# A change to a kernel

A Trainium2 kernel in raw Bass. Each change is traced through the code before it is run; then its result is given, and at the end why.

## The inputs

From the reference program:

~~~python
kernel_name = 'mk_gps_d2_gnn_r32_20c6ea'
~~~

The reference program's inputs, by name, type and shape:

~~~text
x: float32 [3125, 256]
src: int32 [50000]
dst: int32 [50000]
L0_gnn_W1l: float32 [256, 256]
L0_gnn_b1l: float32 [256]
L0_gnn_W1r: float32 [256, 256]
L0_gnn_W2l: float32 [256, 256]
L0_gnn_b2l: float32 [256]
L0_gnn_W2r: float32 [256, 256]
L0_gnn_W3l: float32 [256, 256]
L0_gnn_b3l: float32 [256]
L0_gnn_W3r: float32 [256, 256]
L0_mix_Wqkv: float32 [256, 768]
L0_mix_Wout: float32 [256, 256]
L0_mix_gamma: float32 [256]
L0_ffn_attention_mask: float32 [8, 1, 1, 128]
L0_ffn_wr: float32 [256, 1]
L0_ffn_br: float32 [1]
L0_ffn_w1: float32 [256, 1024]
L0_ffn_b1: float32 [1024]
L0_ffn_w2: float32 [1024, 256]
L0_ffn_b2: float32 [256]
L1_gnn_W: float32 [256, 256]
L1_gnn_att_src: float32 [4, 64]
L1_gnn_att_dst: float32 [4, 64]
L1_gnn_bias: float32 [256]
L1_mix_w_qkv: float32 [256, 768]
L1_mix_b_qkv: float32 [768]
L1_mix_kln_g: float32 [32]
L1_mix_kln_b: float32 [32]
L1_mix_vln_g: float32 [32]
L1_mix_vln_b: float32 [32]
L1_mix_w1: float32 [256, 256]
L1_mix_b1: float32 [256]
L1_mix_w2: float32 [256, 256]
L1_mix_b2: float32 [256]
L1_ffn_sW1: float32 [256, 256]
L1_ffn_sb1: float32 [256]
L1_ffn_sW2: float32 [256, 128]
L1_ffn_sb2: float32 [128]
L1_ffn_sW3: float32 [128, 256]
L1_ffn_sb3: float32 [256]
L1_ffn_eW1: float32 [4, 256, 128]
L1_ffn_eb1: float32 [4, 128]
L1_ffn_eW2: float32 [4, 128, 64]
L1_ffn_eb2: float32 [4, 64]
L1_ffn_eW3: float32 [4, 64, 256]
L1_ffn_eb3: float32 [4, 256]
L1_ffn_gW: float32 [256, 4]
L1_ffn_gb: float32 [4]
~~~

## The kernel

This version passes the check below. Parts that the changes do not touch are left out, as marked.

~~~python
from contextlib import ExitStack
import concourse.bass as bass
from concourse import mybir
F32 = mybir.dt.float32
F16 = mybir.dt.float16
I32 = mybir.dt.int32
BF16 = mybir.dt.bfloat16
ALU = mybir.AluOpType
ACT = mybir.ActivationFunctionType
AX = mybir.AxisListType
N, D, E = 3125, 256, 50000
P = 125
NB = N // P
KC = D // 128
ET = 128
NT = -(-E // ET)
U = 4
NG = -(-NT // U)
SLOTS = 28
AHEAD = SLOTS // U
TURNS = NG // AHEAD
GW = 260
GR = 264
HALF = N // 2
EPS = 1e-5
H1 = 4 * D
HC = H1 // 128
TB = 4
TOK = TB * P
CHOSEN = max(1, N // 2) - 1
ds = bass.ds
def build(nc, I, out):
    with ExitStack() as ctx:
        def sb(name, shape, dt=F32):
            return ctx.enter_context(nc.sbuf_tensor(name, shape, dt))
        def sem(name):
            return ctx.enter_context(nc.semaphore(name))
        bigk = sb("bigk", [128, NB * D])
        bigv = sb("bigv", [128, NB * D])
        bigx = sb("bigx", [128, NB * D])
        bigq = sb("bigq", [128, NB * D])
        ho = sb("ho", [128, D])
        iota = sb("iota", [128, P])
        boff = sb("boff", [128, NB])
        dcol = sb("dcol", [128, NB])
        G = sb("G", [128, SLOTS, GR])
        oh = sb("oh", [128, U, P])
        ident = sb("ident", [128, 128])
        eps = sb("eps", [128, 1])
        ones = sb("ones", [1, P])
        zrow = sb("zrow", [1, 512], BF16)
        idx = sb("idx", [128, NG * U], I32)
        turns = sb("turns", [1, 5], I32)
        dstf = sb("dstf", [128, NG * U])
        qrun = sb("qrun", [1, 2, NB + 1], I32)
        st = sb("st", [128, 2, D])
        rT = sb("rT", [128, 2, KC * 128])
# ... lines 58 to 74 left out
        ty = sb("ty", [P, D])
        xs = sb("xs", [P, D])
        x1s = sb("x1s", [P, D])
        xls = sb("xls", [P, D])
        lst = sb("lst", [P, 2, 10])
        wr = sb("wr", [128, KC])
        wrr = sb("wrr", [128, KC, P])
        br = sb("br", [P, 1])
        b1c = sb("b1c", [128, HC])
        b2r = sb("b2r", [1, D])
        wcol = sb("wcol", [P, NB])
        cnt = sb("cnt", [P, NB, 4])
        sel = sb("sel", [P, NB])
        tril = sb("tril", [P, P])
        triu = sb("triu", [P, P])
        bl = sb("bl", [1, 3, D])
        ed = sb("ed", [128, U, 8])
        rs8 = sb("rs8", [P, 8])
        actw = sb("actw", [P, 1])
        tabh = sb("tabh", [P, NB, 3, 8], BF16)
        wA = sb("wA", [128, 11 * KC * D])
        wB = sb("wB", [128, 2 * KC * H1])
        PS = ctx.enter_context(nc.psum_tensor("PS", [128, 8, 512], F32))
        B = [PS[:, k, :] for k in range(8)]
        psH, psHM, psO = B[1:4]
        psQK, psV = B[4], B[5]
        psC, psA = B[6], B[7]
        tab = [nc.dram_tensor(f"tab{k}", [N, D], F32, kind="Internal").ap() for k in range(3)]
        gtab = nc.dram_tensor("gtab", [N, GR], F32, kind="Internal").ap()
        drow = nc.dram_tensor("drow", [4 * 128, ET], F16, kind="Internal").ap()
# ... lines 105 to 109 left out
        def blk(t, b):
            return t[:, ds(b, 1), :].rearrange("p a d -> p (a d)")
# ... lines 112 to 116 left out
        def part(buf, at, *shape):
            n = 1
            for k in shape:
                n *= k
            v = buf[:, at:at + n]
            names = "abc"[:len(shape)]
            return v.rearrange(f"p ({' '.join(names)}) -> p {' '.join(names)}", **dict(zip(names, shape)))
# ... lines 124 to 161 left out
        def take(*shape):
            nonlocal at
            n = 1
            for k in shape:
                n *= k
            at += n
            return part(wB, at - n, *shape)
        sW1, sW2, sW3 = take(KC, D), take(KC, 128), take(1, D)
        eW1, eW2, eW3 = take(4, KC, 128), take(4, 64), take(4, D)
        gW, sb1, sb2, eb1, eb2 = take(KC, 4), take(KC), take(1), take(4), take(4)
        gT = bigq[:, 0:KC * TOK].rearrange("p (m n) -> p m n", m=KC)
        ffh = [bigq[:, k * TOK:(k + 1) * TOK] for k in range(11)]
        wh = bigq[:, 1024:1024 + 2 * U * GW].rearrange("p (u d) -> p u d", u=2 * U)
        ohT = bigq[0:P, 3200:3712].bitcast(BF16).rearrange("p (k e) -> p k e", k=2)
        dr = bigq[0:P, 3712:3712 + AHEAD * U * ET // 2].bitcast(F16).rearrange("p (k e) -> p k e", k=AHEAD)
        rows = bigk[:, 0:2 * 4 * ET].rearrange("p (a c e) -> p a c e", a=2, c=4)
        rowsi = bigk[:, 1024:2048].bitcast(I32).rearrange("p (a c e) -> p a c e", a=2, c=4)
        red = bigk[:, 2048:2048 + 40]
        redi = bigk[:, 2096:2104].bitcast(I32)
        rowsh = bigk[:, 2200:2200 + 4 * ET // 2].bitcast(F16).rearrange("p (c e) -> p c e", c=4)
        wst = bigv[:, 3200:3200 + 6 * KC * D].rearrange("p (m c d) -> p m c d", m=6, c=KC)
        s_edges = sem("s_edges")
        s_x = [sem(f"s_xin{g}") for g in range(5)]
        s_sage_w = sem("s_sage_w")
        s_consts = sem("s_consts")
        s_pad = sem("s_pad")
        s_edge_rows = sem("s_edge_rows")
        s_edgeT = sem("s_edgeT")
        s_edgeT_out = sem("s_edgeT_out")
        s_wT = sem("s_wT")
        s_wT_out = sem("s_wT_out")
        s_tile_ends = sem("s_tile_ends")
        s_tile_endsT = sem("s_tile_endsT")
        s_runs_step = sem("s_runs_step")
        s_runs = sem("s_runs")
        s_stats = sem("s_stats")
        s_moments = sem("s_moments")
        s_rstd = sem("s_rstd")
        s_dev = sem("s_dev")
        s_normed = sem("s_normed")
        s_table0 = sem("s_table0")
        s_iota = sem("s_iota")
        LAYERS = range(3)
        s_slots = [[sem(f"s_slots{h}_{k}") for k in range(AHEAD)] for h in range(2)]
        s_row_half = sem("s_row_half")
        s_row_kept = sem("s_row_kept")
        s_dst_row = sem("s_dst_row")
        s_es_stored = sem("s_es_stored")
        s_taken = sem("s_taken")
        s_landed = [sem(f"s_landed{k}") for k in range(4)]
        s_free = [sem(f"s_free{k}") for k in range(4)]
        s_onehot = [sem(f"s_onehot{k}") for k in range(4)]
        s_summed = [sem(f"s_summed{k}") for k in range(4)]
        s_sum = sem("s_sum")
        s_mean = sem("s_mean")
# ... lines 217 to 308 left out
        def group_range(eng, b):
            return [eng.value_load(qrun[0:1, k, ds(b, 1)], min_val=k, max_val=NB * NG) for k in range(2)]
        def layer(eng, body):
            for b in range(3):
                body(b, True, b > 0, b > 1, False)
            with eng.Fori(3, NB) as b:
                body(b, True, True, True, True)
            for k in range(3):
                body(NB + k, False, k < 1, k < 2, True)
        def rows_of(b):
            return PS[0:P, ds(3 + b % 2, 1), :].rearrange("p a n -> p (a n)")
        def sums_of(L, b):
            return PS[0:P, ds((L * NB + b) % 2, 1), 0:D + 1].rearrange("p a n -> p (a n)")
        def kv_of(b):
            return PS[0:P, ds(4 + b % 2, 1), :].rearrange("p a n -> p (a n)")
        def stream(eng, begin, step, end, late=None):
            def body(b, first, last):
                q0, q1 = [eng.value_load(qrun[0:1, 0, ds(b + k, 1)], min_val=0, max_val=NB * NG) for k in range(2)]
                begin(b)
                with eng.If(q1 > q0):
                    with eng.Fori(q0, q1) as q:
                        step(b, q, b, q + 1)
                if late and not first:
                    late(b - 1)
                step(b, q1, None if last else b + 1, q1)
                end(b)
            body(0, True, False)
            with eng.Fori(1, NB - 1) as b:
                body(b, False, False)
            body(NB - 1, False, True)
            if late:
                late(NB - 1)
        def ring(q, u):
            return ds(q % AHEAD * U + u, 1)
        @block.sync
        def _(sp):
            sp.wait_ge(s_pad, 2)
            for a, e in enumerate((I["src"], I["dst"])):
                sp.dma_start(rowsi[:, a, 0:full, :], e[0:full * 128 * ET].rearrange("(c p e) -> p c e", p=128, e=ET)).then_inc(s_edges, 16)
                sp.dma_start(rowsi[0:rest, a, full, :], e[full * 128 * ET:(E // ET) * ET].rearrange("(p e) -> p e", e=ET)).then_inc(s_edges, 16)
                sp.dma_start(rowsi[rest:rest + 1, a, full, 0:tail], e[(E // ET) * ET:E].rearrange("(p e) -> p e", p=1)).then_inc(s_edges, 16)
            for g in range(5):
                sp.dma_start(xin[0:P, 5 * g:5 * g + 5, :], I["x"].rearrange("(b p) d -> p b d", p=P)[:, 5 * g:5 * g + 5, :]).then_inc(s_x[g], 16)
            for k in range(3):
                sp.dma_start(wst[:, k, :, :], I[f"L0_gnn_W{k+1}l"].rearrange("(c p) d -> p c d", p=128)).then_inc(s_sage_w, 16)
                sp.dma_start(wst[:, 3 + k, :, :], I[f"L0_gnn_W{k+1}r"].rearrange("(c p) d -> p c d", p=128)).then_inc(s_sage_w, 16)
                sp.dma_start(bl[:, k, :], I[f"L0_gnn_b{k+1}l"].rearrange("(a d) -> a d", a=1)).then_inc(s_sage_w, 16)
            sp.dma_start(Wqkv[:, :, :], I["L0_mix_Wqkv"].rearrange("(c p) d -> p c d", p=128)).then_inc(s_mix_w, 16)
            sp.dma_start(Wout[:, :, :], I["L0_mix_Wout"].rearrange("(c p) d -> p c d", p=128)).then_inc(s_mix_w, 16)
            sp.dma_start(gamma[:, :], I["L0_mix_gamma"].rearrange("(a d) -> a d", a=1).broadcast_to((P, D))).then_inc(s_mix_w, 16)
            sp.dma_start(wr[:, :], I["L0_ffn_wr"].rearrange("(c p) o -> p (c o)", p=128), allow_slow_non_contiguous=True).then_inc(s_mix_w, 16)
            sp.dma_start(br[:, :], I["L0_ffn_br"].rearrange("(a d) -> a d", a=1).broadcast_to((P, 1))).then_inc(s_mix_w, 16)
            sp.dma_start(w1[:, :, :], I["L0_ffn_w1"].rearrange("(c p) d -> p c d", p=128)).then_inc(s_ffn_w, 16)
            sp.dma_start(w2[:, :, :], I["L0_ffn_w2"].rearrange("(c p) d -> p c d", p=128)).then_inc(s_ffn_w, 16)
            sp.dma_start(b1c[:, :], I["L0_ffn_b1"].rearrange("(c p) -> p c", p=128), allow_slow_non_contiguous=True).then_inc(s_ffn_w, 16)
            sp.dma_start(b2r[:, :], I["L0_ffn_b2"].rearrange("(a d) -> a d", a=1)).then_inc(s_ffn_w, 16)
# ... lines 365 to 393 left out
            for a, n in enumerate(("g", "b")):
                for k, t in enumerate(("kln", "vln")):
                    sp.dma_start(gbk[:, a, k * D:(k + 1) * D].rearrange("p (h e) -> p h e", h=8),
                                 I[f"L1_mix_{t}_{n}"].rearrange("(a b e) -> a b e", a=1, b=1).broadcast_to((P, 8, 32))).then_inc(s_biases, 16)
            bs = I["L1_mix_b_qkv"].rearrange("(a h t e) -> t a h e", a=1, t=3, e=32)
            for t in range(3):
# ... lines 400 to 503 left out
        def _(dve):
# ... lines 505 to 548 left out
            dve.wait_ge(s_runs_step, 3)
            dve.tensor_reduce(fl[:, 0:1], gt[:, 0:NG - 1], AX.X, ALU.max).then_inc(s_runs_step, 1)
            dve.tensor_tensor(le, gmin.rearrange("p (b g) -> p b g", b=1).broadcast_to((1, NB, NG)), iota[0:1, 0:NB].rearrange("p (b g) -> p b g", g=1).broadcast_to((1, NB, NG)), ALU.is_le).then_inc(s_runs_step, 1)
            dve.wait_ge(s_runs_step, 5)
            dve.tensor_reduce(qs, le, AX.X, ALU.add).then_inc(s_runs_step, 1)
            dve.tensor_scalar(qg, iota[0:1, 0:NB], float(NG - 1), float(NG), ALU.mult, ALU.add).then_inc(s_runs_step, 1)
            dve.wait_ge(s_runs_step, 7)
            dve.tensor_scalar(qs, qs, 1.0, None, ALU.max).then_inc(s_runs_step, 1)
            dve.wait_ge(s_runs_step, 8)
            dve.tensor_tensor(qg, qg, qs, ALU.subtract).then_inc(s_runs_step, 1)
            dve.wait_ge(s_runs_step, 9)
            dve.scalar_tensor_tensor(out=qs, in0=qg, scalar=fl[:, 0:1], in1=qs, op0=ALU.mult, op1=ALU.add).then_inc(s_runs_step, 1)
            dve.memset(qrun[:, 0, 0:1], 0).then_inc(s_runs_step, 1)
            dve.wait_ge(s_runs_step, 11)
            dve.tensor_copy(qrun[:, 1, 0:NB], qs).then_inc(s_runs, 1)
            dve.tensor_scalar(qg, qs, -1.0, None, ALU.add).then_inc(s_runs_step, 1)
            dve.wait_ge(s_runs_step, 12)
            dve.tensor_copy(qrun[:, 0, 1:NB + 1], qg).then_inc(s_runs, 1)
            tf = bigk[0:1, 3404:3409]
            dve.tensor_scalar(tf[:, 0:1], fl[:, 0:1], float((NB - 1) * NG), float(NG), ALU.mult, ALU.add).then_inc(s_runs_step, 1)
            for k in range(3):
                dve.tensor_scalar(tf[:, k + 1:k + 2], fl[:, 0:1], float((k + 1) * (NB - 1) * TURNS), float((k + 1) * TURNS), ALU.mult, ALU.add).then_inc(s_runs_step, 1)
# ... lines 571 to 580 left out
            for g in range(5):
                dve.wait_ge(s_dev, g + 1)
                dve.reciprocal(mv[0:P, 5 * g:5 * g + 5, 2], mv[0:P, 5 * g:5 * g + 5, 2]).then_inc(s_rstd, 1)
                dve.wait_ge(s_rstd, g + 1)
                for b in range(5 * g, 5 * g + 5):
                    dve.tensor_scalar(h[0:P, b, :], xin[0:P, b, :], mv[0:P, b, 0:1], mv[0:P, b, 2:3], ALU.subtract, ALU.mult).then_inc(s_normed, 1)
            for k in range(6):
                dve.wait_ge(s_wT, k + 1)
                W = (WlT if k < 3 else WrT)[:, k % 3, :, :]
                dve.tensor_copy(W, B[6 + k % 2][:, :].rearrange("p (c o) -> p c o", c=KC)).then_inc(s_wT_out, 1)
            dve.memset(rm[:, :], -3.0e38).then_inc(s_q_softmax, 1)
            dve.sem_inc(s_ln1, 1)
            dve.wait_ge(s_mix_w, 5 * 16)
            for c in range(KC):
                dve.tensor_copy(wrr[:, c, :], wr[:, c:c + 1].broadcast_to((128, P))).then_inc(s_router_w, 1)
            def ln_stats(src, k, n):
                dve.bn_stats(lst[:, k, 0:6], src).then_inc(s_ln1, 1)
                dve.wait_ge(s_ln1, n + 1)
                dve.nop(nofuse=True)
                dve.bn_aggr(lst[:, k, 6:8], lst[:, k, 0:6]).then_inc(s_ln1, 1)
                return n + 2
            for L in LAYERS:
                if L == 1:
# ... lines 604 to 606 left out
                    for c in range(KC):
                        dve.tensor_scalar(dg[:, c, :], ident[:, :], kmx[:, c:c + 1], None, ALU.mult).then_inc(s_kmax, 1)
                    dve.wait_ge(s_kmax_rows, 1)
                    dve.tensor_copy(kmb[:, :], psA[0:P, 0:D]).then_inc(s_kmax, 1)
                    dve.wait_ge(s_kmax, 4)
                if L == 2:
                    dve.wait_ge(s_context, NB + 2)
                    dve.reciprocal(dn[:, :], psC[:, D:D + KC]).then_inc(s_ctx_w, 1)
                    dve.wait_ge(s_ctx_w, 1)
                    dve.tensor_scalar(dn[:, :], dn[:, :], 32.0 ** -0.5, None, ALU.mult).then_inc(s_ctx_w, 1)
                    dve.wait_ge(s_ctx_w, 2)
                    for c in range(KC):
# ... lines 619 to 624 left out
                def one_hots(b, q):
                    for u in range(U):
                        dve.wait_ge(s_summed[L], (q + b) * (U - 1) + max(u, 1))
                        dve.tensor_scalar(oh[:, u, :], iota[:, :], boff[:, ds(b, 1)], dstf[:, ds(q % NG * U + u, 1)], ALU.add, ALU.is_equal).then_inc(s_onehot[L], 1)
                def mean(b):
                    g = L * NB + b
                    S = sums_of(L, b)
                    dve.wait_ge(s_sum, g + 1)
                    dve.tensor_scalar(rdeg[0:P, 0:1], S[:, D:D + 1], 1.0, None, ALU.max).then_inc(s_mean, 1)
                    dve.wait_ge(s_mean, g * 3 + 5)
                    dve.reciprocal(rdeg[0:P, 1:2], rdeg[0:P, 0:1]).then_inc(s_mean, 1)
                    dve.wait_ge(s_mean, g * 3 + 6)
                    dve.tensor_scalar(st[0:P, 1, :], S[:, 0:D], rdeg[0:P, 1:2], None, ALU.mult).then_inc(s_mean, 1)
# ... lines 638 to 673 left out
                def follow_q(b):
                    n = b * 6 + 1
                    dve.wait_ge(s_q_exp, b + 1)
                    dve.tensor_reduce(qst[:, 1, :], heads(qsm[:, :]), AX.X, ALU.add).then_inc(s_q_softmax, 1)
                    dve.wait_ge(s_q_softmax, n + 4)
                    dve.reciprocal(qst[:, 2, :], qst[:, 1, :]).then_inc(s_q_softmax, 1)
                    dve.wait_ge(s_q_softmax, n + 5)
                    dve.tensor_tensor(heads(blk(q_all, b)), heads(qsm[:, :]), qst[:, 2, :].rearrange("p (h e) -> p h e", e=1).broadcast_to((P, 8, 32)), ALU.mult).then_inc(s_q_softmax, 1)
                def body(b, sums, rows_, after, later):
                    if sums:
                        q0, q1 = group_range(dve, b)
                        one_hots(b, q0)
                    if rows_:
                        mean(b - 1)
                        if L == 1:
                            dve.wait_ge(s_context, b)
                            dve.tensor_tensor(ek[:, :], blk(k_all, b - 1), kmb[:, :], ALU.subtract).then_inc(s_k_shifted, 1)
                    if after and L < 2:
                        follow(b - 2)
                    if sums:
                        with dve.If(q1 > q0 + 1):
                            with dve.Fori(q0 + 1, q1) as q:
                                one_hots(b, q)
                    if after and L == 0:
                        follow_q(b - 2)
                    if after and L == 2:
                        follow(b - 2)
# ... lines 701 to 755 left out
            def normed(b):
                dve.wait_ge(s_kv_dev, b * 2 + 1)
                dve.tensor_reduce(ss[:, 0:16], groups(sq, 16), AX.X, ALU.add).then_inc(s_kv_normed, 1)
                dve.wait_ge(s_kv_dev, b * 2 + 2)
                dve.reciprocal(ss[:, 16:32], ss[:, 16:32]).then_inc(s_kv_normed, 1)
                dve.wait_ge(s_kv_normed, b * 3 + 6)
                dve.wait_ge(s_kv_added, b + 1)
                dve.tensor_tensor(groups(kvn, 16), groups(kv_of(b), 16), ss[:, 16:32].rearrange("p (g e) -> p g e", e=1).broadcast_to((P, 16, 32)), ALU.mult).then_inc(s_kv_normed, 1)
# ... lines 764 to 797 left out
            dve.wait_ge(s_fold, 16)
            dve.tensor_tensor(tab8[:, :, 0:4], top, gx, ALU.subtract).then_inc(s_fold, 1)
            dve.scalar_tensor_tensor(out=tab8[:, :, 4:8], in0=top, scalar=0.2, in1=gx, op0=ALU.mult, op1=ALU.subtract).then_inc(s_fold, 1)
            dve.wait_ge(s_fold, 17)
            dve.tensor_tensor(wself, wself, gx, ALU.subtract).then_inc(s_fold, 1)
            dve.wait_ge(s_self_w, 2)
            for k in range(3):
                dve.tensor_copy(tabh[:, :, k, :], tab8 if k == 0 else tabr).then_inc(s_fold, 1)
                if k < 2:
                    dve.wait_ge(s_fold, 21 + 2 * k)
                    dve.tensor_tensor(tabr, tab8 if k == 0 else tabr, tabh[:, :, k, :], ALU.subtract).then_inc(s_fold, 1)
                    dve.wait_ge(s_fold, 22 + 2 * k)
            def mix(g, blocks):
                for k in range(blocks):
                    if k == 0:
                        dve.wait_ge(s_mix_out, g + 1)
                    dve.tensor_tensor(blk(x1_all, g * TB + k), blk(x1_all, g * TB + k), B[4 + k][0:P, 0:D], ALU.add).then_inc(s_mix_added, 1)
# ... lines 815 to 819 left out
            def masks(b, q):
                n = q + b
                dve.wait_ge(s_landed[3], q + 1)
                dve.tensor_scalar(ohT[:, ds(n % 2, 1), :].rearrange("p a e -> p (a e)"), dr[:, ds(q % AHEAD, 1), :].rearrange("p a e -> p (a e)"),
                                  dcol[0:P, ds(b, 1)], None, ALU.is_equal).then_inc(s_onehotT, 1)
            def weights(b, q):
                n = q + b
                X = PS[:, ds(4 + n % 2, 1), 0:24 * U].rearrange("p a (u k h) -> p (a u) h k", u=U, k=3)
                dve.wait_ge(s_spread, n + 1)
                dve.tensor_reduce(ed[:, :, :], X, AX.X, ALU.add).then_inc(s_edge_w, 1)
                dve.wait_ge(s_edge_w, n * 4 + 1)
                dve.tensor_tensor(ed[:, :, :], ed[:, :, :], G[:, ds(q % AHEAD * U, U), D:GR], ALU.mult).then_inc(s_edge_w, 1)
                dve.wait_ge(s_edge_w, n * 4 + 2)
                dve.tensor_tensor(wh[:, ds(n % 2 * U, U), D:GW], ed[:, :, 0:4], ed[:, :, 4:8], ALU.max).then_inc(s_edge_w, 1)
            def edges(b, q, nb, nq):
                n = q + b
                if nb is not None:
                    masks(nb, nq)
                for u in range(U):
                    dve.wait_ge(s_summed[3], n * U + u + 1)
                    dve.tensor_scalar(oh[:, u, :], iota[:, :], boff[:, ds(b, 1)], dstf[:, ds(q % NG * U + u, 1)], ALU.add, ALU.is_equal).then_inc(s_onehot[3], 1)
                w = wh[:, ds(n % 2 * U, U), :]
                dve.wait_ge(s_edge_w, n * 4 + 3)
                dve.tensor_tensor(w[:, :, 0:D].rearrange("p u (h f) -> p u h f", h=4), G[:, ds(q % AHEAD * U, U), 0:D].rearrange("p u (h f) -> p u h f", h=4),
                                  w[:, :, D:GW].rearrange("p u (h f) -> p u h f", f=1).broadcast_to((128, U, 4, 64)), ALU.mult).then_inc(s_edge_w, 1)
                if nb is not None:
                    weights(nb, nq)
            heads4 = lambda t: t.rearrange("p (h f) -> p h f", h=4)
            wide4 = lambda t: t.rearrange("p (h f) -> p h f", f=1).broadcast_to((P, 4, 64))
            def finish(b):
                n = b * 7 + 11
                dve.wait_ge(s_gat, n)
                ws = blk(wself, b)
                S = PS[0:P, ds(b % 2, 1), :].rearrange("p a n -> p (a n)")
                dve.wait_ge(s_own_in, (3 * NB + b + 1) * 16)
                dve.tensor_tensor(heads4(ty[:, :]), heads4(st[0:P, 0, :]), wide4(ws), ALU.mult).then_inc(s_gat, 1)
                dve.wait_ge(s_sum, 3 * NB + b + 1)
                dve.tensor_tensor(rs8[:, 0:4], S[:, D:GW], ws, ALU.add).then_inc(s_gat, 1)
                dve.wait_ge(s_gat, n + 2)
                dve.reciprocal(rs8[:, 4:8], rs8[:, 0:4]).then_inc(s_gat, 1)
                dve.tensor_tensor(ty[:, :], ty[:, :], S[:, 0:D], ALU.add).then_inc(s_gat, 1)
                dve.wait_ge(s_gat, n + 4)
                dve.tensor_tensor(heads4(ty[:, :]), heads4(ty[:, :]), wide4(rs8[:, 4:8]), ALU.mult).then_inc(s_gat, 1)
                dve.wait_ge(s_gat, n + 5)
                dve.tensor_tensor(ty[:, :], ty[:, :], gbias, ALU.add).then_inc(s_gat, 1)
                dve.wait_ge(s_gat, n + 6)
                dve.scalar_tensor_tensor(out=blk(x1_all, b), in0=ty[:, :], scalar=0.0, in1=blk(x1_all, b), op0=ALU.max, op1=ALU.add).then_inc(s_gat, 1)
                dve.wait_ge(s_gat, n + 7)
                dve.bn_stats(st6[0:P, ds(b, 1), :].rearrange("p a k -> p (a k)"), blk(x1_all, b)).then_inc(s_ln3, 1)
            masks(0, 0)
            weights(0, 0)
            stream(dve, lambda b: None, edges, lambda b: None, finish)
            dve.wait_ge(s_ln3, NB)
            for b in range(NB):
                dve.bn_aggr(mv[0:P, b, 0:2], st6[0:P, b, :]).then_inc(s_ln3, 1)
            dve.wait_ge(s_ln3_dev, 1)
            dve.reciprocal(mv[0:P, :, 2], mv[0:P, :, 2]).then_inc(s_ln3, 1)
            dve.wait_ge(s_ln3, 2 * NB + 1)
            with dve.Fori(0, NB) as b:
                dve.wait_ge(s_ln3_T, b + 1)
                dve.tensor_scalar(xls[:, :], blk(x1_all, b), mv[0:P, ds(b, 1), 0:1].rearrange("p a k -> p (a k)"), mv[0:P, ds(b, 1), 2:3].rearrange("p a k -> p (a k)"), ALU.subtract, ALU.mult).then_inc(s_ln3, 1)
            wide = lambda t: t.broadcast_to((P, NB, 4))
            dve.wait_ge(s_gates_out, NB + 1)
            dve.tensor_reduce(g1, gl, AX.X, ALU.max).then_inc(s_top2, 1)
            dve.wait_ge(s_top2, 1)
            dve.tensor_tensor(gx, gl, wide(g1), ALU.subtract).then_inc(s_top2, 1)
            dve.wait_ge(s_top2_exp, 1)
            dve.tensor_reduce(g1, gx, AX.X, ALU.add).then_inc(s_top2, 1)
# ... lines 888 to 904 left out
            dve.wait_ge(s_top2, n + 1)
            dve.tensor_tensor(gp, gx, wide(g1), ALU.subtract).then_inc(s_top2, 1)
            dve.wait_ge(s_top2_exp, 2)
            dve.scalar_tensor_tensor(out=gp, in0=gr2, scalar=2.0, in1=gp, op0=ALU.is_lt, op1=ALU.mult).then_inc(s_top2, 1)
# ... lines 909 to 948 left out
                def own_rows(t):
                    act.wait_ge(s_ownT, L * NB + t + 1)
                    act.dma_start(st[0:P, 0, :], tab[L][ds(t * P, P), :]).then_inc(s_own_in, 16)
                def x_rows(t):
                    act.wait_ge(s_ln1, t * 12 + 1)
                    act.dma_start(xs[:, :], I["x"][ds(t * P, P), :]).then_inc(s_x_rows, 16)
# ... lines 955 to 957 left out
                def body(b, sums, rows_, after, later):
                    if rows_:
                        t = b - 1
                        if L == 2:
                            act.wait_ge(s_qT_out, t + 1)
                            act.activation(qsm[:, :], blk(q_all, t), ACT.Copy).then_inc(s_q_rows, 1)
                        if L == 1:
                            act.wait_ge(s_k_shifted, t + 1)
                            act.activation(ek[:, :], ek[:, :], ACT.Exp).then_inc(s_k_exp, 1)
                        act.wait_ge(s_meanT, L * NB + t + 1)
                        act.activation(rT[:, :, 0:KC * P], psHM[:, :].rearrange("p (a n) -> p a n", a=2)[:, :, 0:KC * P], ACT.Copy).then_inc(s_features, 1)
                        if sums:
                            own_rows(t + 1)
                        if L == 2:
                            act.wait_ge(s_qT, t + 1)
                            act.activation(qT[:, :], psV[:, 0:KC * P], ACT.Copy).then_inc(s_qT_out, 1)
                    if later and L == 2:
                        t = b - 3
                        act.wait_ge(s_ln1_T, t + 2)
                        act.activation(xlT[:, :, ds(t * P, P)], psA[:, 0:KC * P].rearrange("p (c n) -> p c n", c=KC), ACT.Copy).then_inc(s_ln1_T_out, 1)
                        act.wait_ge(s_router, t + 1)
                        act.activation(wrow[:, ds(t * P, P)], psC[0:P, 0:P], ACT.Identity, bias=br[:, :]).then_inc(s_router_out, 1)
                    if after:
                        t = b - 2
                        if L == 0:
                            act.wait_ge(s_q_softmax, t * 6 + 3)
                            act.activation(qsm[:, :], qsm[:, :], ACT.Exp).then_inc(s_q_exp, 1)
                        if L == 2:
                            for k in range(2):
                                act.wait_ge(s_ln1, t * 12 + 3 + 7 * k)
                                act.activation(lst[:, k, 8:9], lst[:, k, 7:8], ACT.Sqrt, bias=eps[0:P, :]).then_inc(s_ln1_dev, 1)
                            if rows_:
                                x_rows(b - 1)
                    if rows_:
                        t = b - 1
                        if L < 2:
                            act.wait_ge(s_rows, L * NB + t + 1)
                            if L or not isinstance(b, int) or b > 1:
                                act.wait_ge(s_stored, (L * NB + t) * 16)
                            act.activation(ho[0:P, :], psO[0:P, 0:D], ACT.Relu).then_inc(s_relu, 1)
                            act.wait_ge(s_relu, L * NB + t + 2)
                            act.dma_start(tab[L + 1][ds(t * P, P), :], ho[0:P, :]).then_inc(s_stored, 16)
                        if L == 0:
                            act.wait_ge(s_qkv, t + 1)
                            act.activation(blk(k_all, t), psV[0:P, 0:D], ACT.Copy).then_inc(s_kv_out, 1)
                            act.activation(blk(v_all, t), psV[0:P, D:2 * D], ACT.Copy).then_inc(s_kv_out, 1)
# ... lines 1004 to 1008 left out
            def ffn(g, blocks):
                for m in range(HC):
                    act.wait_ge(s_inner, g * HC + m + 1)
                    act.activation(hT[:, m, 0:blocks * P], B[m % 4][:, 0:blocks * P], ACT.Gelu_apprx_tanh, bias=b1c[:, m:m + 1]).then_inc(s_gelu, 1)
                act.wait_ge(s_wcol, NB + 1)
                act.wait_ge(s_outer, g + 1)
                for k in range(blocks):
                    act.activation(blk(yw, g * TB + k), B[4 + k][0:P, 0:D], ACT.Identity, scale=wcol[:, ds(g * TB + k, 1)]).then_inc(s_scaled, 1)
# ... lines 1017 to 1022 left out
            def rows_in(b):
                act.wait_ge(s_ln2, b * 6 + 3)
                act.activation(lst[:, 0, 8:9], lst[:, 0, 7:8], ACT.Sqrt, bias=eps[0:P, :]).then_inc(s_ln2_dev, 1)
                act.wait_ge(s_ln2_T, b + 2)
                act.activation(rT[:, 0, 0:KC * P], psH[:, 0:KC * P], ACT.Copy).then_inc(s_ln2_T_out, 1)
                act.activation(xT(b), two(psH), ACT.Copy).then_inc(s_ln2_T_out, 1)
            def normed(b):
                act.wait_ge(s_proj, b * 2 + 2)
                act.activation(sq, kv_of(b), ACT.Square).then_inc(s_kv_dev, 1)
                act.wait_ge(s_kv_normed, b * 3 + 5)
                act.activation(ss[:, 16:32], ss[:, 0:16], ACT.Sqrt, scale=1.0 / 32, bias=eps[0:P, :]).then_inc(s_kv_dev, 1)
            def table_rows(b):
                act.wait_ge(s_proj, b * 2 + 1)
                act.wait_ge(s_out_free, b + 1)
                act.activation(hs, psO[0:P, 0:D + 8], ACT.Copy).then_inc(s_table_row, 1)
                act.activation(blk(asd, b), psO[0:P, D:D + 8], ACT.Copy).then_inc(s_att_out, 1)
# ... lines 1039 to 1054 left out
            def mix(g, blocks):
                for m in range(KC):
                    act.wait_ge(s_mix_in, g * KC + m + 1)
                    act.activation(gT[:, m, 0:blocks * P], B[m][:, 0:blocks * P], ACT.Gelu, bias=bpp[:, m:m + 1]).then_inc(s_mix_gelu, 1)
# ... lines 1059 to 1061 left out
            def own_rows(b):
                act.dma_start(st[0:P, 0, :], gtab[ds(b * P, P), 0:D]).then_inc(s_own_in, 16)
            def freed(b, q, nb, nq):
                if nb is b:
                    act.wait_ge(s_edge_w, (q + b) * 4 + 4)
                    act.sem_inc(s_free[3], 1)
            def next_own(b):
                if not (isinstance(b, int) and b == NB - 1):
                    act.wait_ge(s_gat, b * 7 + 12)
                    own_rows(b + 1)
# ... lines 1072 to 1083 left out
            def turned(b):
                act.wait_ge(s_ln3_T, b + 2)
                act.wait_ge(s_gates, b + 1)
                act.activation(rT[:, 0, 0:KC * P], psH[:, 0:KC * P], ACT.Copy).then_inc(s_ln3_T_out, 1)
                act.activation(xT(b), two(psH), ACT.Copy).then_inc(s_ln3_T_out, 1)
            def gates(b):
                act.wait_ge(s_gates, b + 2)
                act.activation(blk(gl, b), psO[0:P, 0:4], ACT.Copy).then_inc(s_gates_out, 1)
# ... lines 1092 to 1100 left out
            def experts(g, blocks):
                n = blocks * P
                bias = [sb1[:, 0:1], sb1[:, 1:2]] + [eb1[:, k:k + 1] for k in range(4)] + [sb2[:, 0:1]] + [eb2[0:64, k:k + 1] for k in range(4)]
                for k in range(11):
                    rows_ = 64 if k >= 7 else 128
                    act.wait_ge(s_experts, g * 11 + k + 1)
                    act.activation(ffh[k][0:rows_, 0:n], B[k % 2][0:rows_, 0:n], ACT.Relu, bias=bias[k]).then_inc(s_experts_out, 1)
# ... lines 1108 to 1111 left out
        def _(pe):
            pe.wait_ge(s_consts, 16)
            pe.wait_ge(s_edge_rows, 1)
            for c in range(4):
                for a in range(2):
                    k = 2 * c + a
                    if k >= 4:
                        pe.wait_ge(s_edgeT_out, k - 3)
                    pe.transpose(B[k % 4][:, 0:chunk_rows[c]], rows[0:chunk_rows[c], a, c, :], ident[0:chunk_rows[c], 0:chunk_rows[c]]).then_inc(s_edgeT, 1)
            pe.wait_ge(s_tile_ends, 8)
            for q in range(2):
                for c in range(4):
                    pe.transpose(B[4 + q][0:1, 128 * c:128 * c + 128], red[:, 8 + 4 * q + c:9 + 4 * q + c], ident[:, :]).then_inc(s_tile_endsT, 1)
            pe.wait_ge(s_sage_w, 9 * 16)
            for k in range(6):
                if k >= 2:
                    pe.wait_ge(s_wT_out, k - 1)
                for cd in range(KC):
                    for co in range(KC):
                        last = pe.transpose(B[6 + k % 2][:, cd * D + co * 128:cd * D + co * 128 + 128], wst[:, k, co, cd * 128:cd * 128 + 128], ident[:, :])
                last.then_inc(s_wT, 1)
            pe.wait_ge(s_wT_out, 6)
            pe.wait_ge(s_runs, 3)
            for L in LAYERS:
                pe.sem_inc(s_summed[L], U - 1)
                pe.sem_inc(s_free[L], AHEAD)
                if L == 0:
                    pe.sem_inc(s_ownT, 1)
                    pe.sem_inc(s_mean, 4)
                    pe.wait_ge(s_mix_w, 5 * 16)
                if L == 1:
                    pe.wait_ge(s_q_softmax, 6 * NB + 1)
# ... lines 1144 to 1149 left out
                if L == 2:
                    pe.matmul(psC[:, 0:D + KC], zrow[:, 0:128], zrow[:, 0:D + KC], start=False, stop=True, skip_group_check=True).then_inc(s_context, 1)
                    pe.wait_ge(s_ctx_w, 4)
                    for c in range(KC):
# ... lines 1154 to 1159 left out
                def add(b, q, first):
                    pe.wait_ge(s_landed[L], q + 1)
                    for u in range(U):
                        pe.wait_ge(s_onehot[L], (q + b) * U + u + 1)
                        m = pe.matmul(sums_of(L, b), oh[:, u, :], G[:, ring(q, u), 0:D + 1].rearrange("p a d -> p (a d)"),
                                      start=first and u == 0, stop=False, skip_group_check=True)
                        if u:
                            m.then_inc(s_summed[L], 1)
                        elif not first:
                            m.then_inc(s_free[L], 1)
                def to_features(to, src, signal):
                    for c in range(KC):
                        m = pe.transpose(to[:, c * P:c * P + P], src[:, c * 128:c * 128 + 128], ident[0:P, 0:P])
                    m.then_inc(signal, 1)
                def body(b, sums, rows_, after, later):
# ... lines 1175 to 1194 left out
                    if sums:
                        with pe.If(q1 > q0 + 1):
                            with pe.Fori(q0 + 1, q1) as q:
                                add(b, q, False)
                        pe.matmul(sums_of(L, b), zrow[:, 0:P], zrow[:, 0:D + 1], start=False, stop=True, skip_group_check=True).then_inc(s_sum, 1)
                    if rows_:
                        t = b - 1
                        pe.wait_ge(s_features, g + 1)
                        if L < 2:
                            pe.wait_ge(s_relu, g + 1)
                        elif not (isinstance(b, int) and b < 3):
                            pe.wait_ge(s_ln1, (b - 2) * 12 + 1)
                        O = psO[0:P, 0:D] if L < 2 else rows_of(t)[:, 0:D]
                        for c in range(KC):
                            pe.matmul(O, rT[:, 0, c * P:c * P + P], WrT[:, L, c, :], start=(c == 0), stop=False)
                        pe.matmul(O, ones[:, :], bl[:, L, :], start=False, stop=False)
                        for c in range(KC):
                            m = pe.matmul(O, rT[:, 1, c * P:c * P + P], WlT[:, L, c, :], start=False, stop=(c == KC - 1))
                        m.then_inc(s_rows, 1)
                        if L == 0:
                            if not (isinstance(b, int) and b < 2):
                                pe.wait_ge(s_q_softmax, (b - 2) * 6 + 3)
                            pe.wait_ge(s_kv_out, t * 2 + 2)
                            for c in range(KC):
                                pe.matmul(psQK[0:P, 0:D], rT[:, 0, c * P:c * P + P], Wqkv[:, c, 0:D], start=(c == 0), stop=(c == KC - 1))
# ... lines 1220 to 1242 left out
                for k in range(NB - AHEAD):
                    pe.wait_ge(s_landed[L], swept * ((NB - 1) * (NG - 1) + k + 1) + NG)
                    pe.sem_inc(s_free[L], 1)
            pe.wait_ge(s_ffn_w, 4 * 16)
# ... lines 1247 to 1286 left out
            def rows_in(b):
                pe.wait_ge(s_ln2, b * 6 + 5)
                for c in range(KC):
                    m = pe.transpose(psH[:, c * P:c * P + P], xls[:, c * 128:c * 128 + 128], ident[0:P, 0:P])
                m.then_inc(s_ln2_T, 1)
            def project(b):
                pe.wait_ge(s_ln2_T_out, b * 2 + 3)
                pe.wait_ge(s_att_out, b + 1)
                for c in range(KC):
                    m = pe.matmul(psO[0:P, 0:D + 8], rT[:, 0, c * P:c * P + P], Wg[:, c, :], start=(c == 0), stop=(c == KC - 1))
                m.then_inc(s_proj, 1)
                pe.wait_ge(s_kv_normed, b * 3 + 1)
                for c in range(KC):
                    pe.matmul(kv_of(b), rT[:, 0, c * P:c * P + P], Wkv[:, c, :], start=(c == 0), stop=False)
                pe.matmul(kv_of(b), ones[:, :], bkv, start=False, stop=True).then_inc(s_proj, 1)
            def kv_sum(b):
                pe.wait_ge(s_kv_affine, b * 2 + 2)
                for c in range(KC):
                    m = pe.matmul(psC[:, c * 128:c * 128 + 128], kvn[:, c * 128:c * 128 + 128], kvn[:, D + c * 128:D + c * 128 + 128], start=False, stop=False, skip_group_check=True)
                m.then_inc(s_kv_added, 1)
# ... lines 1307 to 1353 left out
            def spread(b, q):
                n = q + b
                pe.wait_ge(s_onehotT, n + 1)
                for u in range(U):
                    m = pe.matmul(PS[:, ds(4 + n % 2, 1), 24 * u:24 * u + 24].rearrange("p a h -> p (a h)"),
                                  ohT[:, ds(n % 2, 1), u * ET:u * ET + ET].rearrange("p a e -> p (a e)"), tabh[:, ds(b, 1), :, :].rearrange("p a k h -> p (a k h)"), start=True, stop=True)
                m.then_inc(s_spread, 1)
            def edges(b, q, nb, nq):
                n = q + b
                S = PS[0:P, ds(b % 2, 1), 0:GW].rearrange("p a n -> p (a n)")
                if nb is not None:
                    spread(nb, nq)
                pe.wait_ge(s_edge_w, n * 4 + 4)
                for u in range(U):
                    pe.wait_ge(s_onehot[3], n * U + u + 1)
                    pe.matmul(S, oh[:, u, :], wh[:, ds(n % 2 * U + u, 1), :].rearrange("p a d -> p (a d)"), start=False, stop=False, skip_group_check=True).then_inc(s_summed[3], 1)
            def begin(b):
                pe.wait_ge(s_gat, b * 7 + 1)
                pe.matmul(PS[0:P, ds(b % 2, 1), 0:GW].rearrange("p a n -> p (a n)"), zrow[:, 0:P], zrow[:, 0:GW], start=True, stop=False, skip_group_check=True)
            def end(b):
                pe.matmul(PS[0:P, ds(b % 2, 1), 0:GW].rearrange("p a n -> p (a n)"), zrow[:, 0:P], zrow[:, 0:GW], start=False, stop=True, skip_group_check=True).then_inc(s_sum, 1)
            pe.wait_ge(s_fold, 25)
            spread(0, 0)
            stream(pe, begin, edges, end)
            pe.wait_ge(s_moe_w, 14 * 16)
# ... lines 1379 to 1382 left out
            def turned(b):
                pe.wait_ge(s_ln3, 2 * NB + 2 + b)
                pe.wait_ge(s_ln3_T_out, b * 2 + 3)
                for c in range(KC):
                    m = pe.transpose(psH[:, c * P:c * P + P], xls[:, c * 128:c * 128 + 128], ident[0:P, 0:P])
                m.then_inc(s_ln3_T, 1)
            def gates(b):
                pe.wait_ge(s_ln3_T_out, b * 2 + 4)
                pe.wait_ge(s_gates_out, b + 1)
                for c in range(KC):
                    pe.matmul(psO[0:P, 0:4], rT[:, 0, c * P:c * P + P], gW[:, c, :], start=(c == 0), stop=False)
                pe.matmul(psO[0:P, 0:4], ones[:, :], gbr, start=False, stop=True).then_inc(s_gates, 1)
            turned(0)
            with pe.Fori(1, NB) as b:
# ... lines 1397 to 1426 left out
_INS = (["x", "src", "dst"] + [f"L0_gnn_{n}" for k in (1, 2, 3) for n in (f"W{k}l", f"b{k}l", f"W{k}r")]
# ... lines 1428 to 1431 left out
def kernel(**inputs):
# ... lines 1433 to 1438 left out
    for name in _INS:
        a = _np.ascontiguousarray(inputs[name])
        arrays[f"in_{name}_dram"] = a
        args[name] = nc.dram_tensor(f"in_{name}_dram", a.shape, _mybir.dt.from_np(a.dtype), kind="ExternalInput").ap()
    out = nc.dram_tensor("out_0_dram", (N, D), F32, kind="ExternalOutput").ap()
# ... lines 1444 to 1447 left out
~~~

## The check

Each version is built for the chip and then run in the instruction-level simulator with its race detector on. The run must end, and the outputs must be finite and agree with the reference within bounds. A version can fail by a data race, a semaphore race, a deadlock, NaN or inf, wrong values, a read of memory that it has not written, or a refusal by the build. The simulator fills memory that was never written with NaN and refuses most reads of bytes that still belong to an earlier tile.

## Change 1, to the kernel above

~~~diff
--- before.py
+++ after.py
@@ -45,6 +45,7 @@
         dcol = sb("dcol", [128, NB])
         G = sb("G", [128, SLOTS, GR])
         oh = sb("oh", [128, U, P])
+        iotab = sb("iotab", [128, 2, P])
         ident = sb("ident", [128, 128])
         eps = sb("eps", [128, 1])
         ones = sb("ones", [1, P])
@@ -87,7 +88,9 @@
         sel = sb("sel", [P, NB])
         tril = sb("tril", [P, P])
         triu = sb("triu", [P, P])
-        bl = sb("bl", [1, 3, D])
+        bl = sb("bl", [3, 3, D])
+        blh = sb("blh", [3, 3, D], BF16)
+        onesh = sb("onesh", [3, P], BF16)
         ed = sb("ed", [128, U, 8])
         rs8 = sb("rs8", [P, 8])
         actw = sb("actw", [P, 1])
@@ -171,9 +174,10 @@
         gW, sb1, sb2, eb1, eb2 = take(KC, 4), take(KC), take(1), take(4), take(4)
         gT = bigq[:, 0:KC * TOK].rearrange("p (m n) -> p m n", m=KC)
         ffh = [bigq[:, k * TOK:(k + 1) * TOK] for k in range(11)]
-        wh = bigq[:, 1024:1024 + 2 * U * GW].rearrange("p (u d) -> p u d", u=2 * U)
-        ohT = bigq[0:P, 3200:3712].bitcast(BF16).rearrange("p (k e) -> p k e", k=2)
-        dr = bigq[0:P, 3712:3712 + AHEAD * U * ET // 2].bitcast(F16).rearrange("p (k e) -> p k e", k=AHEAD)
+        wh = bigq[:, 1000:1000 + 2 * U * GW].rearrange("p (u d) -> p u d", u=2 * U)
+        ohT = bigq[0:P, 3080:3592].bitcast(BF16).rearrange("p (k e) -> p k e", k=2)
+        dr = bigq[0:P, 3592:3592 + AHEAD * U * ET // 2].bitcast(F16).rearrange("p (k e) -> p k e", k=AHEAD)
+        ohg = bigq[:, 5384:5384 + 2 * U * P].rearrange("p (u n) -> p u n", u=2 * U)
         rows = bigk[:, 0:2 * 4 * ET].rearrange("p (a c e) -> p a c e", a=2, c=4)
         rowsi = bigk[:, 1024:2048].bitcast(I32).rearrange("p (a c e) -> p a c e", a=2, c=4)
         red = bigk[:, 2048:2048 + 40]
@@ -190,6 +194,7 @@
         s_edgeT_out = sem("s_edgeT_out")
         s_wT = sem("s_wT")
         s_wT_out = sem("s_wT_out")
+        s_bias_parts = sem("s_bias_parts")
         s_tile_ends = sem("s_tile_ends")
         s_tile_endsT = sem("s_tile_endsT")
         s_runs_step = sem("s_runs_step")
@@ -204,6 +209,7 @@
         LAYERS = range(3)
         s_slots = [[sem(f"s_slots{h}_{k}") for k in range(AHEAD)] for h in range(2)]
         s_row_half = sem("s_row_half")
+        s_block_iota = sem("s_block_iota")
         s_row_kept = sem("s_row_kept")
         s_dst_row = sem("s_dst_row")
         s_es_stored = sem("s_es_stored")
@@ -352,7 +358,7 @@
             for k in range(3):
                 sp.dma_start(wst[:, k, :, :], I[f"L0_gnn_W{k+1}l"].rearrange("(c p) d -> p c d", p=128)).then_inc(s_sage_w, 16)
                 sp.dma_start(wst[:, 3 + k, :, :], I[f"L0_gnn_W{k+1}r"].rearrange("(c p) d -> p c d", p=128)).then_inc(s_sage_w, 16)
-                sp.dma_start(bl[:, k, :], I[f"L0_gnn_b{k+1}l"].rearrange("(a d) -> a d", a=1)).then_inc(s_sage_w, 16)
+                sp.dma_start(bl[:, k, :], I[f"L0_gnn_b{k+1}l"].rearrange("(a d) -> a d", a=1).broadcast_to((3, D))).then_inc(s_sage_w, 16)
             sp.dma_start(Wqkv[:, :, :], I["L0_mix_Wqkv"].rearrange("(c p) d -> p c d", p=128)).then_inc(s_mix_w, 16)
             sp.dma_start(Wout[:, :, :], I["L0_mix_Wout"].rearrange("(c p) d -> p c d", p=128)).then_inc(s_mix_w, 16)
             sp.dma_start(gamma[:, :], I["L0_mix_gamma"].rearrange("(a d) -> a d", a=1).broadcast_to((P, D))).then_inc(s_mix_w, 16)
@@ -588,6 +594,25 @@
                 dve.wait_ge(s_wT, k + 1)
                 W = (WlT if k < 3 else WrT)[:, k % 3, :, :]
                 dve.tensor_copy(W, B[6 + k % 2][:, :].rearrange("p (c o) -> p c o", c=KC)).then_inc(s_wT_out, 1)
+            n = 0
+            rest1, rest2, acc = [t[0:3, 0:D] for t in (ty, xs, xls)]
+            for k in range(3):
+                b, bh = bl[:, k, :], blh[:, k, :]
+                mid = x1s[0:3, 0:D // 2].bitcast(BF16)
+                dve.tensor_copy(bh, b).then_inc(s_bias_parts, 1)
+                dve.wait_ge(s_bias_parts, n + 1)
+                dve.tensor_tensor(rest1, b, bh, ALU.subtract).then_inc(s_bias_parts, 1)
+                dve.tensor_scalar(acc, bh, ident[0:3, 0:1], None, ALU.mult).then_inc(s_bias_parts, 1)
+                dve.wait_ge(s_bias_parts, n + 3)
+                dve.tensor_copy(mid, rest1).then_inc(s_bias_parts, 1)
+                dve.wait_ge(s_bias_parts, n + 4)
+                dve.tensor_tensor(rest2, rest1, mid, ALU.subtract).then_inc(s_bias_parts, 1)
+                dve.scalar_tensor_tensor(out=acc, in0=mid, scalar=ident[0:3, 1:2], in1=acc, op0=ALU.mult, op1=ALU.add).then_inc(s_bias_parts, 1)
+                dve.wait_ge(s_bias_parts, n + 6)
+                dve.scalar_tensor_tensor(out=bh, in0=rest2, scalar=ident[0:3, 2:3], in1=acc, op0=ALU.mult, op1=ALU.add).then_inc(s_bias_parts, 1)
+                n += 7
+                dve.wait_ge(s_bias_parts, n)
+            dve.memset(onesh[:, :], 1.0).then_inc(s_bias_parts, 1)
             dve.memset(rm[:, :], -3.0e38).then_inc(s_q_softmax, 1)
             dve.sem_inc(s_ln1, 1)
             dve.wait_ge(s_mix_w, 5 * 16)
@@ -835,15 +860,18 @@
                 n = q + b
                 if nb is not None:
                     masks(nb, nq)
-                for u in range(U):
-                    dve.wait_ge(s_summed[3], n * U + u + 1)
-                    dve.tensor_scalar(oh[:, u, :], iota[:, :], boff[:, ds(b, 1)], dstf[:, ds(q % NG * U + u, 1)], ALU.add, ALU.is_equal).then_inc(s_onehot[3], 1)
                 w = wh[:, ds(n % 2 * U, U), :]
                 dve.wait_ge(s_edge_w, n * 4 + 3)
                 dve.tensor_tensor(w[:, :, 0:D].rearrange("p u (h f) -> p u h f", h=4), G[:, ds(q % AHEAD * U, U), 0:D].rearrange("p u (h f) -> p u h f", h=4),
                                   w[:, :, D:GW].rearrange("p u (h f) -> p u h f", f=1).broadcast_to((128, U, 4, 64)), ALU.mult).then_inc(s_edge_w, 1)
+                dve.wait_ge(s_block_iota, b + 1)
+                dve.wait_ge(s_summed[3], n * U)
+                dve.tensor_tensor(ohg[:, ds(n % 2 * U, U), :], iotab[:, ds(b % 2, 1), :].broadcast_to((128, U, P)),
+                                  dstf[:, ds(q % NG * U, U)].rearrange("p (u n) -> p u n", n=1).broadcast_to((128, U, P)), ALU.is_equal).then_inc(s_onehot[3], 1)
                 if nb is not None:
                     weights(nb, nq)
+            def begin(b):
+                dve.tensor_scalar(iotab[:, ds(b % 2, 1), :].rearrange("p a n -> p (a n)"), iota[:, :], boff[:, ds(b, 1)], None, ALU.add).then_inc(s_block_iota, 1)
             heads4 = lambda t: t.rearrange("p (h f) -> p h f", h=4)
             wide4 = lambda t: t.rearrange("p (h f) -> p h f", f=1).broadcast_to((P, 4, 64))
             def finish(b):
@@ -868,7 +896,7 @@
                 dve.bn_stats(st6[0:P, ds(b, 1), :].rearrange("p a k -> p (a k)"), blk(x1_all, b)).then_inc(s_ln3, 1)
             masks(0, 0)
             weights(0, 0)
-            stream(dve, lambda b: None, edges, lambda b: None, finish)
+            stream(dve, begin, edges, lambda b: None, finish)
             dve.wait_ge(s_ln3, NB)
             for b in range(NB):
                 dve.bn_aggr(mv[0:P, b, 0:2], st6[0:P, b, :]).then_inc(s_ln3, 1)
@@ -1131,6 +1159,7 @@
                         last = pe.transpose(B[6 + k % 2][:, cd * D + co * 128:cd * D + co * 128 + 128], wst[:, k, co, cd * 128:cd * 128 + 128], ident[:, :])
                 last.then_inc(s_wT, 1)
             pe.wait_ge(s_wT_out, 6)
+            pe.wait_ge(s_bias_parts, 22)
             pe.wait_ge(s_runs, 3)
             for L in LAYERS:
                 pe.sem_inc(s_summed[L], U - 1)
@@ -1207,7 +1236,7 @@
                         O = psO[0:P, 0:D] if L < 2 else rows_of(t)[:, 0:D]
                         for c in range(KC):
                             pe.matmul(O, rT[:, 0, c * P:c * P + P], WrT[:, L, c, :], start=(c == 0), stop=False)
-                        pe.matmul(O, ones[:, :], bl[:, L, :], start=False, stop=False)
+                        pe.matmul(O, onesh[:, :], blh[:, L, :], start=False, stop=False)
                         for c in range(KC):
                             m = pe.matmul(O, rT[:, 1, c * P:c * P + P], WlT[:, L, c, :], start=False, stop=(c == KC - 1))
                         m.then_inc(s_rows, 1)
@@ -1364,9 +1393,9 @@
                 if nb is not None:
                     spread(nb, nq)
                 pe.wait_ge(s_edge_w, n * 4 + 4)
+                pe.wait_ge(s_onehot[3], n + 1)
                 for u in range(U):
-                    pe.wait_ge(s_onehot[3], n * U + u + 1)
-                    pe.matmul(S, oh[:, u, :], wh[:, ds(n % 2 * U + u, 1), :].rearrange("p a d -> p (a d)"), start=False, stop=False, skip_group_check=True).then_inc(s_summed[3], 1)
+                    pe.matmul(S, ohg[:, ds(n % 2 * U + u, 1), :].rearrange("p a n -> p (a n)"), wh[:, ds(n % 2 * U + u, 1), :].rearrange("p a d -> p (a d)"), start=False, stop=False, skip_group_check=True).then_inc(s_summed[3], 1)
             def begin(b):
                 pe.wait_ge(s_gat, b * 7 + 1)
                 pe.matmul(PS[0:P, ds(b % 2, 1), 0:GW].rearrange("p a n -> p (a n)"), zrow[:, 0:P], zrow[:, 0:GW], start=True, stop=False, skip_group_check=True)
~~~

### Trace

1. Hunks in order.
 - New SBUF `iotab` [128,2,125]; `bl` grows to 3 partitions; new `blh` [3,3,256] BF16 and `onesh` [3,125] BF16.
 - In `bigq`, `wh` moves to 1000, `ohT` to 3080 and `dr` to 3592; `ohg` is new at 5384.
 - New semaphores `s_bias_parts` and `s_block_iota`.
 - The `bl` DMA broadcasts to 3 partitions.
 - DVE gets a bias-splitting section, using `ty`, `xs`, `xls`, `x1s` as scratch.
 - DVE `edges` in the attention phase drops the four `oh` writes and their waits for one `ohg` write after the multiply. A new DVE `begin` writes `iotab` and is passed to `stream`.
 - PE waits `s_bias_parts` 22, uses the BF16 bias matmul, and in `edges` waits `s_onehot[3]` once and reads `ohg`.

2. `bigq` ranges, in fp32 columns.
 - `gT` ends at KC*TOK = 1000. `wh` has 2*4*260 = 2080 columns, so 1000 to 3080.
 - `ohT` takes 512 columns (1024 bf16, two slots of 512), to 3592.
 - `dr` takes 7*4*128/2 = 1792, to 5384. `ohg` takes 8*125 = 1000, to 6384, within 6400.
 - None of these overlap. `ffh` reaches 5500 but belongs to the later expert phase, whose ACT writes wait on `s_experts`, from PE matmuls issued after every `ohg` matmul. The Trainium skill's tensor engine page says matmuls complete in program order.
 - Definitions in lines 124 to 161 are left out, so any other tenant of the `bigq` tail is not visible.

3. Space. The growth is 1000 + 1536 + 250 bytes per partition; `bl` keeps 3072 because extra partitions cost nothing. Lines 58 to 74 hide further buffers, so the full total cannot be formed.

4. Bias inputs: are `bl` and `ident` ready when DVE reads them? The DVE section follows `dve.wait_ge(s_wT, k + 1)` up to 6. PE increments `s_wT` only after `pe.wait_ge(s_consts, 16)` and `pe.wait_ge(s_sage_w, 9 * 16)`. There are 9 DMAs of 16 on `s_sage_w`, so the total is full and the `bl` data has landed. The broadcast source has a zero step and the destination names each element once.

5. Bias arithmetic, k=0, n=0.
 - The copy makes the count 1. After wait 1, `rest1 = b - bh` (2) and `acc = bh*ident[0:3,0:1]` (3).
 - After wait 3, `mid` (4). After wait 4, `rest2` (5) and `acc += mid*ident[:,1]` (6).
 - After wait 6, `bh = rest2*ident[:,2] + acc` (7), then wait 7.
 - Every read-after-write is behind a wait, as the vector engine page demands for operations on the same engine. The final overwrite of `bh` follows completion of both its readers.
 - The `ident` columns are (1,0,0), (0,1,0), (0,0,1). Partition 0 therefore holds the high part, partition 1 the middle, partition 2 the low. Ones of height 3 sum them to the bias at near fp32 precision.
 - k=1 ends at 14, k=2 at 21, the memset gives 22, and PE waits for exactly 22.

6. Bias scratch. `x1s[0:3, 0:128].bitcast(BF16)` gives 256 elements, matching D. Can the ACT DMA into `xs` overlap the section? `x_rows` waits `s_ln1` at t*12+1; the first increment, `dve.sem_inc(s_ln1, 1)`, follows `dve.wait_ge(s_bias_parts, 21)`, so all scratch uses have finished by then. The SBUF tensor inputs all start at partition 0, so the quadrant hazard does not arise. The Python names `n` and `b` are reused, but the printed nested functions take their own parameters or assign their own.

7. Bias matmul: `onesh` [3,125] against `blh[:, L, :]` [3,256] gives [125,256], both BF16 with contraction 3, into the open fp32 group with `start=False`. The kernel already mixes BF16 `zrow` matmuls with fp32 ones in one group. `psO` timing is unchanged.

8. One-hot values. `begin(b)` writes `iota + boff[b]` into slot b%2. The new operation compares it, broadcast to [128,4,125], with `dstf[:, 4 columns]`, also broadcast. This is the same equality as before for each u. The output slice `ds(n % 2 * U, U)` has shape [128,4,125], and PE reads row n%2*4+u, matching `wh`'s index.

9. `iotab` order. The read follows `dve.wait_ge(s_block_iota, b + 1)`: 1 in block 0, 13 in block 12, 25 in block 24, with one increment per block. Is slot b%2 still being read when `begin(b)` overwrites it? For b=2, block 0 used that slot. `finish(0)` ran inside body(1), and its `dve.wait_ge(s_sum, 3 * NB + b + 1)` needs PE's end of block 0. PE got there through `pe.wait_ge(s_onehot[3], n + 1)` for block 0's last group, so the old read has finished.

10. `ohg` reuse. The original wait for `oh[:, u]` at n*U+u+1 fits an initial count of U; the line giving it is left out. The new wait n*U then means matmuls through group n-2 are done. At n=0 it needs 0, at n=1 it needs 4, at n=2 it needs 8 (the seed plus group 0), and group 2 overwrites group 0's slot. At a block boundary q repeats while b rises, so n still steps by one. Reuse distance two matches the two slots.

11. The removed waits also covered `wh`. They required group n-1 to be complete before `weights(nb, nq)` wrote group n+1's D:GW columns into slot (n+1)%2, the slot group n-1 reads. The new wait covers only n-2. Is a race open?
 - `weights` for n+1 first executes `dve.wait_ge(s_spread, n + 2)`. PE issues `spread(nb, nq)` at the top of `edges(n)`, after all four matmuls of group n-1.
 - Matmuls complete in program order, so spread n+1's increment proves group n-1 has finished reading. For n=1, spread(2) follows group 0's matmuls, and slot 0 is free.

12. The multiply of columns 0:D now runs before the `s_summed` wait. It writes slot n%2, last read by group n-2. It waits `s_edge_w` n*4+3, which needs `weights(n)`, which needed spread n, issued after group n-2. For n=2, spread(2) follows group 0. That write is also ordered.

13. Counts. `s_edge_w` still gets four per group: reduce, multiply, max, wide multiply. PE waits n*4+4. `s_onehot[3]` gets one per group and PE waits n+1: 1, 2, and so on. The ACT release of G waits n*4+4, the wide multiply, which is still G's last reader. `ohT` and PSUM banks 4 and 5 keep their waits: `masks` for n+1 comes after `weights(n)` saw spread n.

14. Can a cycle form? DVE group n needs matmuls through n-2 only. PE group n needs `masks` n+1, the wide multiply n and `ohg` n, all issued by DVE before `weights(n+1)`, which waits on the spread PE issues first. `finish(b-1)` waits for a block whose last `ohg` is already issued. At the last step `nb` is None on both engines. Nothing closes a loop.

15. Weighing. No printed line yields a fault. The riskiest access is the `wh` write for group n+1 after the `s_summed` waits were loosened; it is closed by `dve.wait_ge(s_spread, n + 1)` in `weights`, together with PE's completion order. What remains open is unprinted: the hidden allocations and any other user of the `bigq` tail. The forecast is a pass.

Verdict before the run: it passes the check (chance of passing: 86 in 100).

### Result

The version was refused by the build.

~~~text
AssertionError: a register-held lhsT / LDWEIGHTS address is not supported with float32 operands
  line 1406, in _: stream(pe, begin, edges, end)
  line 341, in stream: body(0, True, False)
  line 336, in body: step(b, q, b, q + 1)
  line 1398, in edges: pe.matmul(S, ohg[:, ds(n % 2 * U + u, 1), :].rearrange("p a n -> p (a n)"), wh[:, ds(n % 2 * U + u, 1), :].rearrange("p a d -> p (a d)"), start=False, stop=False, skip_group_check=True).then_inc(s_summed[3], 1)
~~~

## Trying a fix

The build refuses a float32 stationary operand whose address is held in a register. The named call is the attention matmul in PE `edges`: its `lhsT` is `ohg[:, ds(n % 2 * U + u, 1), :]`, where `n = q + b` and `q` comes from `value_load`, so the change's two-slot `ohg` set this off. The earlier `oh[:, u, :]` had a fixed address; `wh` is the moving operand, and `ohT` is BF16. No other printed matmul has the slip. With float32 operands, a repair needs fixed stationary addresses, and this one keeps one write for all four one-hots. `oh` supplies them. With one slot, group n must wait for all matmuls of group n-1, so `n * U` becomes `n * U + U`, the old loop's last count. This place needs no branch on parity.

~~~diff
--- before.py
+++ after.py
@@ -178,5 +178,4 @@
         ohT = bigq[0:P, 3080:3592].bitcast(BF16).rearrange("p (k e) -> p k e", k=2)
         dr = bigq[0:P, 3592:3592 + AHEAD * U * ET // 2].bitcast(F16).rearrange("p (k e) -> p k e", k=AHEAD)
-        ohg = bigq[:, 5384:5384 + 2 * U * P].rearrange("p (u n) -> p u n", u=2 * U)
         rows = bigk[:, 0:2 * 4 * ET].rearrange("p (a c e) -> p a c e", a=2, c=4)
         rowsi = bigk[:, 1024:2048].bitcast(I32).rearrange("p (a c e) -> p a c e", a=2, c=4)
@@ -866,6 +865,6 @@
                                   w[:, :, D:GW].rearrange("p u (h f) -> p u h f", f=1).broadcast_to((128, U, 4, 64)), ALU.mult).then_inc(s_edge_w, 1)
                 dve.wait_ge(s_block_iota, b + 1)
-                dve.wait_ge(s_summed[3], n * U)
-                dve.tensor_tensor(ohg[:, ds(n % 2 * U, U), :], iotab[:, ds(b % 2, 1), :].broadcast_to((128, U, P)),
+                dve.wait_ge(s_summed[3], n * U + U)
+                dve.tensor_tensor(oh[:, :, :], iotab[:, ds(b % 2, 1), :].broadcast_to((128, U, P)),
                                   dstf[:, ds(q % NG * U, U)].rearrange("p (u n) -> p u n", n=1).broadcast_to((128, U, P)), ALU.is_equal).then_inc(s_onehot[3], 1)
                 if nb is not None:
@@ -1396,5 +1395,5 @@
                 pe.wait_ge(s_onehot[3], n + 1)
                 for u in range(U):
-                    pe.matmul(S, ohg[:, ds(n % 2 * U + u, 1), :].rearrange("p a n -> p (a n)"), wh[:, ds(n % 2 * U + u, 1), :].rearrange("p a d -> p (a d)"), start=False, stop=False, skip_group_check=True).then_inc(s_summed[3], 1)
+                    pe.matmul(S, oh[:, u, :], wh[:, ds(n % 2 * U + u, 1), :].rearrange("p a d -> p (a d)"), start=False, stop=False, skip_group_check=True).then_inc(s_summed[3], 1)
             def begin(b):
                 pe.wait_ge(s_gat, b * 7 + 1)
~~~

The stationary address is again fixed for each `u`, so the refusal goes. `n * U + U` is reachable: the old loop waited for it at `u = 3`, and PE group n-1 needs only work DVE issued earlier, so no cycle forms. `oh` cannot be overwritten while read. The tail of `bigq` is no longer touched by one-hots. Remaining risk is what the refusal hid: the BF16 bias path and the moved regions. A pass is likely. Chance of passing: 85 in 100.

The patched version passed the check.

The run confirms that fixed stationary addresses cure the refusal; it did not run on a chip. The second one-hot slot is given up: group n's one-hots now wait for group n-1's matmuls, which one buffer needs. The single write for four tiles stays. In the try, "`q` comes from `value_load`" is false for the call in the message: there `q` is the `Fori` loop value, and `value_load` gives its bounds `q0` and `q1`.

## Why change 1 failed

The rule comes from the assertion itself: a float32 stationary operand needs an address known when the kernel is built. Before the change the Python integer `u` alone chose the tile in `oh`, and that protected the matmul. A register-held index remained allowed for the moving operand `wh`, and for the stationary `ohT` in `spread`, which is BF16.

On a chip. The build refuses this version, so no program exists and nothing reaches a chip.

The trace in hindsight. No step checked the operand form. Step 8 noted only that "PE reads row n%2*4+u, matching `wh`'s index", and so treated a stationary and a moving operand as alike. Step 7 checked shape and dtype for the bias matmul; nothing similar was done for the `ohg` matmul.

The printed code offered a contrast. Float32 stationary operands printed in a loop over a register, such as `oh[:, u, :]` and `rT[:, 0, c * P:c * P + P]`, have static addresses, while the register-indexed `ohT[:, ds(n % 2, 1), ...]` is BF16. Among the printed lines, the change made the first float32 stationary operand whose offset depends on `n`. That pattern showed the place to question.

In step 15, "No printed line yields a fault" is false, since the refused call is a printed line; the step ranked the `wh` write as the riskiest access and missed this operand. The build stopped before the orders argued in steps 9 to 14 could be tested. The patched version keeps the bias split, `iotab` and the moved `bigq` ranges, and its pass covers them together; step 10's reuse distance of two no longer applies.

To carry over. When a change indexes a matmul's stationary operand by a value held in a register, such as a runtime loop's counter, check its dtype: this builder refuses a register-held lhsT address with float32 operands.
